# A change to a kernel

A Trainium2 kernel in raw Bass. Each change is traced through the code before it is run; then its result is given, and at the end why.

## The inputs

The reference program's inputs, by name, type and shape:

~~~text
x: float32 [4, 512, 128]
ctx_1024: float32 [4, 154, 128]
mask_Bx1xSxS2_ik1: int32 [4, 1, 512, 154]
L0_attn_Wk: float32 [128, 128]
L0_attn_Wq: float32 [128, 128]
L0_attn_Wv: float32 [128, 128]
L0_xattn_wq: float32 [128, 128]
L0_xattn_bq: float32 [128]
L0_xattn_wk: float32 [128, 128]
L0_xattn_bk: float32 [128]
L0_xattn_wv: float32 [128, 128]
L0_xattn_bv: float32 [128]
L0_xattn_wo: float32 [128, 128]
L0_xattn_bo: float32 [128]
L0_ffn_Wq: float32 [128, 128]
L0_ffn_bq: float32 [128]
L0_ffn_Wk: float32 [128, 128]
L0_ffn_bk: float32 [128]
L0_ffn_Wv: float32 [128, 128]
L0_ffn_bv: float32 [128]
L0_ffn_Wo: float32 [128, 128]
L0_ffn_bo: float32 [128]
L0_ffn_Wg: float32 [128, 8]
L0_ffn_bg: float32 [8]
L0_ffn_W1: float32 [8, 128, 512]
L0_ffn_b1: float32 [8, 512]
L0_ffn_W2: float32 [8, 512, 128]
L0_ffn_b2: float32 [8, 128]
L0_ffn_g1: float32 [128]
L0_ffn_be1: float32 [128]
L0_ffn_g2: float32 [128]
L0_ffn_be2: float32 [128]
~~~

## The kernel

This version passes the check below. Parts that the changes do not touch are left out, as marked.

~~~python
from contextlib import ExitStack
import numpy as np
import concourse.bass as bass
from concourse import mybir
F32 = mybir.dt.float32
F32R = mybir.dt.float32r
BF16 = mybir.dt.bfloat16
I32 = mybir.dt.int32
ALU = mybir.AluOpType
ACT = mybir.ActivationFunctionType
AX = mybir.AxisListType
P = 128
B = 4
S = 512
T = S // P
D = 128
H = 16
DH = D // H
HG = 4
G = H // HG
BLK = P // HG
KC = 154
KT0 = KC - P
NE = 8
FF = 512
FC = FF // P
NJ = NE * FC
Y_BANKS = (6, 7, 2, 3, 1, 0)
EPS = 1e-5
NEG = -1e30
SCALE_A = float(1.0 / np.sqrt(np.float32(D)))
SCALE_H = float(1.0 / np.sqrt(np.float32(DH)))
ROW_B1 = 0
ROW_XBQ, ROW_XBK, ROW_FBQ, ROW_FBK, ROW_G1, ROW_BE1 = range(NJ, NJ + 6)
NROWS = NJ + 6
COL_FBQR, COL_FBKR = NROWS, NROWS + 1
VEC_XBV, VEC_XBO, VEC_FBV, VEC_FBO, VEC_G2, VEC_BE2 = range(6)
def shape_constants():
# ... lines 39 to 60 left out
    cos = np.tile(np.cos(emb).T, (H, 1)).astype(np.float32)
    sin = np.tile(np.sin(emb).T, (H, 1)).astype(np.float32)
# ... lines 63 to 65 left out
    misc[:, 8:8 + T * NE] = np.tile(NE - np.arange(NE), T)[None, :]
    return dict(eye=eye, tri=tri, sel=sel, rep=rep, rot=rot, cos=cos, sin=sin, misc=misc)
class Own:
    def __init__(self, eng, sem, per):
        self.eng, self.sem, self.per, self.base, self.n = eng, sem, per, 0, 0
    def start(self, b):
        assert self.n in (0, self.per), (self.n, self.per)
        self.base, self.n = b * self.per, 0
    def inc(self, ins):
        self.n += 1
        return ins.then_inc(self.sem, 1)
    def wait(self):
        if self.n:
            self.eng.wait_ge(self.sem, self.base + self.n)
def build(nc, x, ctx_in, mask, w, consts, comb_dram, out):
    stack = ExitStack()
    with stack:
        def sb(name, shape, dt=F32):
            return stack.enter_context(nc.sbuf_tensor(name, shape, dt))
        def sem(name):
            return stack.enter_context(nc.semaphore(name))
# ... lines 87 to 106 left out
        w1 = sb("w1", [P, NE, FF])
        w2 = sb("w2", [P, NJ, D])
        b2 = sb("b2", [NE, D])
        rows = sb("rows", [NROWS, P])
        cols = sb("cols", [P, NROWS + 2])
# ... lines 112 to 137 left out
        khi = sb("khi", [P, S], F32R)
        klo = sb("klo", [P, S], F32R)
        qhi = sb("qhi", [P, S], F32R)
        qlo = sb("qlo", [P, S], F32R)
        kst = sb("kst", [P, G, S], F32R)
        ktail = sb("ktail", [P, G, P], F32R)
        qst = sb("qst", [P, G, S], F32R)
        q2st = sb("q2st", [P, G, S], F32R)
# ... lines 146 to 163 left out
        x1T = sb("x1T", [P, S])
        gt = sb("gt", [P, 10, T, NE])
        gs = sb("gs", [P, 8, T])
        comb = sb("comb", [P, T, NE])
        combT = sb("combT", [NE, S])
        hT = sb("hT", [P, 2, S])
        hhi = sb("hhi", [P, 2, S], F32R)
        rT = sb("rT", [P, S])
        wsp = [t[:].rearrange("p (m r) s -> p m r s", r=2) for t in (qst, q2st)]
        x1hi, x1lo = qhi, qlo
        hlo = [khi, klo]
        ys = [onT[:], r1[:].rearrange("p t d -> p (t d)")]
        outb = sb("outb", [P, T, D])
        bank = [stack.enter_context(nc.psum_tensor(f"bank{i}", [P, 512], F32)) for i in range(8)]
        k = {name: sem(name) for name in (
# ... lines 179 to 188 left out
            "f_proj", "f_rope", "f_full", "f_hi", "f_lo", "f_v", "f_st_mm", "f_qst0", "f_st", "f_s1", "f_max",
            "f_q2_mm", "f_q2", "f_s2", "f_exp", "f_av", "f_ot", "hat3b_ready", "r1_ready",
            "g_logits", "g_shift", "g_exp", "g_comb", "g_turned", "combT_ready", "comb_stored", "comb_loaded",
            "x1_split", "w_hi", "w_lo", "h_ready", "h_act", "h_hi", "h_hi_act", "h_lo", "y_part", "y_scaled", "b2_mm",
            "rT_begun", "rT_added", "r_turned", "x2b_ready",
            "out_ready", "out_stored",
            "act_own", "dve_own", "dve_front", "experts_loaded",
        )}
        def w_of(e, i):
            return w2[:, FC * e:FC * (e + 1), :].rearrange("p c d -> p (c d)") if i else w1[:, e, :]
        block = stack.enter_context(nc.Block())
        LN = 4
        @block.sync
# ... lines 202 to 229 left out
            def load_x(b):
                sp.dma_start(xin[:], x[bass.ds(b, 1)].rearrange("b (t p) d -> p (b t) d", p=P)).then_inc(k["x_loaded"], 16)
            def load_ctx(b):
                sp.dma_start(ctx[:, 0, :], ctx_in[bass.ds(b, 1), 0:P, :].rearrange("b k d -> (b k) d")).then_inc(k["ctx_loaded"], 16)
                sp.dma_start(ctx[0:KT0, 1, :], ctx_in[bass.ds(b, 1), P:KC, :].rearrange("b k d -> (b k) d")).then_inc(k["ctx_loaded"], 16)
            def load_mask(b):
                sp.dma_start(msk[:], mask[bass.ds(b, 1)].rearrange("b o (t p) k -> p (b o t) k", p=P)).then_inc(k["mask_loaded"], 16)
# ... lines 237 to 245 left out
            def results(b):
                sp.wait_ge(k["combT_ready"], b + 1)
                sp.dma_start(comb_dram, combT[:]).then_inc(k["comb_stored"], 16)
                sp.wait_ge(k["comb_stored"], b * 16 + 16)
                sp.dma_start(combB.rearrange("p e s -> p (e s)"),
                             comb_dram.rearrange("e s -> (e s)").partition_broadcast(P)).then_inc(k["comb_loaded"], 16)
                sp.wait_ge(k["out_ready"], b + 1)
                sp.dma_start(out[bass.ds(b, 1)].rearrange("b (t p) d -> p (b t) d", p=P), outb[:]).then_inc(k["out_stored"], 16)
# ... lines 254 to 264 left out
        def _(pool):
            for tile in (ktail, nm):
                pool.memset(tile[:].bitcast(F32), 0.0).then_inc(k["zeroed"], 1)
            for tile in (vx, vxt, vf):
                pool.memset(tile[:], 0.0).then_inc(k["zeroed"], 1)
            pool.memset(mTt[:], 0.0).then_inc(k["zeroed"], 1)
            pool.wait_ge(k["zeroed"], 6)
            pool.memset(vx[:, :, DH:DH + 1], 1.0).then_inc(k["zeroed"], 1)
            pool.memset(vf[:, :, :, DH:DH + 1], 1.0).then_inc(k["zeroed"], 1)
            pool.wait_ge(k["front_loaded"], 16 * N_FRONT_LOADS)
            def rstd_of(b, n):
                pool.wait_ge(k["ln_var"], b * LN + n + 1)
                pool.tensor_tensor(rstd[:], ve[:], exponent, ALU.pow).then_inc(k["ln_rstd"], 1)
            def batch(b, last):
                pool.wait_ge(k["a_done"], b + 1)
                pool.tensor_tensor(xab[:], xa[:], vecs[:, VEC_XBO, :].unsqueeze(1).to_broadcast([P, T, D]), ALU.add).then_inc(k["xab_ready"], 1)
                rstd_of(b, 1)
                rstd_of(b, 2)
                pool.tensor_tensor(x2b[:], x2[:], vecs[:, VEC_BE2, :].unsqueeze(1).to_broadcast([P, T, D]), ALU.add).then_inc(k["x2b_ready"], 1)
                pool.wait_ge(k["ln_hat"], T * (b * LN + 3))
                pool.tensor_tensor(hat3b[:], hat3[:], vecs[:, VEC_FBO, :].unsqueeze(1).to_broadcast([P, T, D]), ALU.add).then_inc(k["hat3b_ready"], 1)
                def w_low(e):
                    for i in range(2):
                        pool.wait_ge(k["w_hi"], 2 * (NE * b + e) + i + 1)
                        pool.tensor_tensor(wsp[i][:, 1, e % 2, :], w_of(e, i), wsp[i][:, 0, e % 2, :],
                                           ALU.subtract).then_inc(k["w_lo"], 1)
                def add_expert(e):
                    pool.wait_ge(k["y_scaled"], NE * b + e + 1)
                    if e:
                        pool.wait_ge(k["rT_added"], (NE - 1) * b + e)
                    else:
                        pool.wait_ge(k["rT_begun"], b + 1)
                    pool.tensor_tensor(rT[:], rT[:], ys[e % 2], ALU.add).then_inc(k["rT_added"], 1)
                pool.wait_ge(k["experts_loaded"], 32)
                w_low(0)
                w_low(1)
                rstd_of(b, 3)
                w_low(2)
                w_low(3)
                w_low(4)
                if not last:
                    rstd_of(b + 1, 0)
                w_low(5)
                add_expert(0)
                add_expert(1)
                w_low(6)
                add_expert(2)
                add_expert(3)
                add_expert(4)
                w_low(7)
                add_expert(5)
                add_expert(6)
                pool.wait_ge(k["end_var"], b + 1)
                pool.tensor_tensor(rstd[:], ve[:], exponent, ALU.pow).then_inc(k["end_rstd"], 1)
            rstd_of(0, 0)
            pool.wait_ge(k["loaded"], 16 * N_LOADS)
            with pool.Fori(0, B - 1) as b:
                batch(b, False)
            batch(B - 1, True)
        @block.scalar
        def _(act):
            own = Own(act, k["act_own"], ACT_STEPS)
            def ln_evac(b, n):
                act.wait_ge(k["ln_turned"], b * LN + n + 1)
                if n == 3:
                    for dst in (x1hi, x1T):
                        ins = act.activation(dst[:], bank[0][:], ACT.Identity, bias=cols[:, ROW_BE1:ROW_BE1 + 1],
                                             scale=cols[:, ROW_G1:ROW_G1 + 1])
                    ins.then_inc(k["ln_T"], 1)
                else:
                    act.activation(hatT[:], bank[0][:], ACT.Copy).then_inc(k["ln_T"], 1)
            def attention_out(b, n):
                act.wait_ge(k["on_turned"], 2 * b + n + 1)
                act.activation(onT[:], bank[0][:], ACT.Copy).then_inc(k["onT_ready"], 1)
            def front(b):
                ln_evac(b, 0)
                act.wait_ge(k["a_proj"], 3 * b + 1)
                act.activation(kTa[:], bank[1][:], ACT.Copy).then_inc(k["a_k"], 1)
                act.wait_ge(k["a_proj"], 3 * b + 3)
                act.activation(va[:].rearrange("p t d -> p (t d)"), bank[0][:], ACT.Copy).then_inc(k["a_v"], 1)
            def batch(b, last):
                own.start(b)
                for t in range(T):
                    act.wait_ge(k["a_max"], T * b + t + 1)
                    n = (t + 1) * P
                    act.activation(pa[:, t, 0:n], bank[4 + t][:, 0:n], ACT.Exp, bias=nmas[:, t:t + 1],
                                   scale=SCALE_A, accum_out=rsa[:, t:t + 1]).then_inc(k["a_probs"], 1)
                for t in range(T):
                    act.wait_ge(k["a_turned"], T * b + t + 1)
                    n = (t + 1) * P
                    act.activation(pTa[:, t, 0:n], bank[t][:, 0:n], ACT.Copy).then_inc(k["a_probsT"], 1)
                act.wait_ge(k["c_turned"], b + 1)
                act.activation(ctxT[:], bank[5][:, 0:KC], ACT.Copy).then_inc(k["ctxT_ready"], 1)
                act.wait_ge(k["m_turned"], b + 1)
                own.inc(act.activation(mT[:], bank[6][:].bitcast(BF16)[:, 0:S], ACT.Copy))
                act.activation(mTt[0:KT0, :], bank[7][0:KT0, :].bitcast(BF16)[:, 0:S], ACT.Copy).then_inc(k["mT_ready"], 1)
                act.wait_ge(k["x_proj"], 3 * b + 1)
                act.activation(khi[:, 0:KC], bank[1][:, 0:KC], ACT.Identity,
                               bias=cols[:, ROW_XBK:ROW_XBK + 1]).then_inc(k["x_khi"], 1)
                for i in range(2):
                    act.wait_ge(k["x_kst_mm"], 2 * b + i + 1)
# ... lines 366 to 374 left out
                def copy_xq2(g):
                    act.wait_ge(k["x_q2_mm"], G * b + g + 1)
                    act.activation(q2st[:, g, :], bank[g][:], ACT.Copy).then_inc(k["x_q2"], 1)
# ... lines 378 to 391 left out
                for i, hi in ((0, qhi), (1, khi)):
                    act.wait_ge(k["f_full"], 2 * b + i + 1)
                    act.activation(hi[:], rope_f[:, i, :], ACT.Copy).then_inc(k["f_hi"], 1)
                act.wait_ge(k["f_st_mm"], 2 * G * b + 2)
                act.activation(kst[:, 0, :], bank[ST_BANKS[1]][:], ACT.Identity, bias=ones_row).then_inc(k["f_st"], 1)
                def copy_stacks(g):
                    act.wait_ge(k["f_st_mm"], 2 * (G * b + g) + 1)
                    act.activation(qst[:, g, :], bank[ST_BANKS[2 * g]][:], ACT.Copy).then_inc(k["f_st"], 1)
                    act.wait_ge(k["f_st_mm"], 2 * (G * b + g) + 2)
                    act.activation(kst[:, g, :], bank[ST_BANKS[2 * g + 1]][:], ACT.Identity, bias=ones_row).then_inc(k["f_st"], 1)
                def copy_q2(g):
                    act.wait_ge(k["f_q2_mm"], G * b + g + 1)
                    act.activation(q2st[:, g, :], bank[q2_bank(g)][:], ACT.Copy).then_inc(k["f_q2"], 1)
                copy_stacks(1)
                copy_stacks(2)
                copy_q2(0)
                copy_stacks(3)
                for g in range(G):
                    for c in range(T):
                        for i in range(2):
# ... lines 412 to 415 left out
                            for q in range(2):
                                act.activation(px[:, c % 2, 2 * i + q, :], bank[4 + 2 * i + q][:],
                                               ACT.Exp, scale=SCALE_H).then_inc(k["f_exp"], 1)
                            if c == T - 1 and i == 0 and g + 1 < G:
                                copy_q2(g + 1)
                        if g and c == 0:
                            act.wait_ge(k["f_av"], T * G * b + g * T)
                            act.activation(ot[:, g - 1, :], bank[3][:], ACT.Copy).then_inc(k["f_ot"], 1)
                act.wait_ge(k["f_av"], T * G * (b + 1))
                act.activation(ot[:, G - 1, :], bank[3][:], ACT.Copy).then_inc(k["f_ot"], 1)
                def w_high(e, i):
                    if e >= 2 and i:
                        act.wait_ge(k["y_part"], NJ * b + FC * (e - 1))
                    act.activation(wsp[i][:, 0, e % 2, :], w_of(e, i), ACT.Copy).then_inc(k["w_hi"], 1)
                act.wait_ge(k["experts_loaded"], 32)
                for e in range(2):
                    w_high(e, 0)
                    w_high(e, 1)
                attention_out(b, 1)
                ln_evac(b, 3)
                act.wait_ge(k["g_shift"], b + 1)
                act.activation(gt[:, 1].rearrange("p t e -> p (t e)"), gt[:, 0].rearrange("p t e -> p (t e)"),
                               ACT.Exp).then_inc(k["g_exp"], 1)
                for j in range(NJ):
                    act.wait_ge(k["h_ready"], NJ * b + j + 1)
                    if j >= 2:
                        act.wait_ge(k["h_lo"], NJ * b + j - 1)
                    act.activation(hT[:, j % 2, :], bank[4 + j % 2][:], ACT.Gelu,
                                   bias=cols[:, ROW_B1 + j:ROW_B1 + j + 1]).then_inc(k["h_act"], 1)
                    if j in HI_ON_ACT:
                        act.wait_ge(k["y_part"], NJ * b + j - 1)
                        act.activation(hhi[:, j % 2, :], bank[4 + j % 2][:], ACT.Gelu,
                                       bias=cols[:, ROW_B1 + j:ROW_B1 + j + 1]).then_inc(k["h_hi_act"], 1)
                    if j == COMB_AT:
                        act.wait_ge(k["g_turned"], b + 1)
                        act.activation(combT[:], bank[0][0:NE, :], ACT.Copy).then_inc(k["combT_ready"], 1)
                    e, c = divmod(j - 1 - FC, FC)
                    if e >= 0 and e + 2 < NE and c < 2:
                        w_high(e + 2, c)
                if not last:
                    front(b + 1)
                assert own.n == ACT_STEPS
# ... lines 458 to 463 left out
        def _(dve):
# ... lines 465 to 469 left out
            def ln_stats(own, ready, src):
                for t in range(T):
                    own.inc(dve.bn_stats(stats[:, t, :], src[:, t, :]))
                ln_moments(own, ready)
            def ln_moments(own, ready):
                own.wait()
                own.inc(dve.tensor_tensor(lnw[:, 0, :], stats[:, :, 1], stats[:, :, 4], ALU.add))
                own.inc(dve.tensor_tensor(lnw[:, 1, :], stats[:, :, 1], stats[:, :, 4], ALU.subtract))
                own.inc(dve.tensor_tensor(lnw[:, 2, :], stats[:, :, 2], stats[:, :, 5], ALU.add))
                own.wait()
                own.inc(dve.tensor_tensor(lnw[:, 3, :], lnw[:, 1, :], lnw[:, 1, :], ALU.mult))
                own.inc(dve.tensor_scalar(lnw[:, 4, :], lnw[:, 2, :], 1.0 / D, EPS, ALU.mult, ALU.add))
                own.inc(dve.tensor_scalar(mean[:], lnw[:, 0, :], 0.5, None, ALU.mult))
                own.wait()
                dve.scalar_tensor_tensor(ve[:], lnw[:, 3, :], 0.25, lnw[:, 4, :], ALU.mult, ALU.add).then_inc(ready, 1)
            def ln_rows(src, dst, ready):
                for t in range(T):
                    dve.tensor_scalar(dst[:, t, :], src[:, t, :], mean[:, t:t + 1], rstd[:, t:t + 1],
                                      ALU.subtract, ALU.mult).then_inc(ready, 1)
            def layer_norm(b, n, src, dst):
                ln_stats(own, k["ln_var"], src)
                dve.wait_ge(k["ln_rstd"], b * LN + n + 1)
                ln_rows(src, dst, k["ln_hat"])
            def bc(v):
                return vecs[:, v, :].unsqueeze(1).to_broadcast([P, T, D])
            def normalise_heads(b, n):
                for t in range(T):
                    dve.wait_ge(k["o_turned"], T * (2 * b + n) + t + 1)
                    heads = bank[4 + t][:].rearrange("p (h c) -> p h c", c=BLK)
                    own.inc(dve.reciprocal(rs[:, t, :].unsqueeze(2), heads[:, :, DH:DH + 1]))
                    own.wait()
                    dve.tensor_tensor(on[:, t, :].rearrange("p (h d) -> p h d", d=DH), heads[:, :, 0:DH],
                                      rs[:, t, :].unsqueeze(2).to_broadcast([P, H, DH]), ALU.mult).then_inc(k["on_ready"], 1)
            front = Own(dve, k["dve_front"], FRONT_STEPS)
            def front_stats(b, t):
                if t == 0:
                    front.start(b)
                    dve.wait_ge(k["x_loaded"], 16 * b + 16)
                front.inc(dve.bn_stats(stats[:, t, :], xin[:, t, :]))
            def front_moments(b):
                ln_moments(front, k["ln_var"])
            def front_rows(b):
                dve.wait_ge(k["ln_rstd"], b * LN + 1)
                ln_rows(xin, hat, k["ln_hat"])
            def front_queries(b):
                dve.wait_ge(k["a_proj"], 3 * b + 2)
                dve.tensor_copy(qTa[:], bank[2][:]).then_inc(k["a_q"], 1)
            def front_maxima(b):
                for t in range(T):
                    dve.wait_ge(k["a_scores"], T * b + t + 1)
                    front.inc(dve.tensor_reduce(nma[:, t:t + 1], bank[4 + t][:, 0:(t + 1) * P], AX.X, ALU.max, negate=True))
                    front.wait()
                    dve.tensor_scalar(nmas[:, t:t + 1], nma[:, t:t + 1], SCALE_A, None, ALU.mult).then_inc(k["a_max"], 1)
                assert front.n == FRONT_STEPS, front.n
            def batch(b, last):
# ... lines 525 to 581 left out
                for i in range(2):
# ... lines 583 to 587 left out
                    dve.wait_ge(k["f_rope"], 2 * (2 * b + i + 1))
                    dve.tensor_tensor(rope_f[:, i, :], rope_t[:, 2 * i, :], rope_t[:, 2 * i + 1, :], ALU.add).then_inc(k["f_full"], 1)
                    dve.wait_ge(k["f_full"], 2 * b + i + 1)
                for i, hi, lo in ((0, qhi, qlo), (1, khi, klo)):
                    dve.wait_ge(k["f_hi"], 2 * b + i + 1)
                    dve.tensor_tensor(lo[:], rope_f[:, i, :], hi[:], ALU.subtract).then_inc(k["f_lo"], 1)
                dve.wait_ge(k["f_st_mm"], 2 * G * b + 1)
                dve.tensor_copy(qst[:, 0, :], bank[ST_BANKS[0]][:]).then_inc(k["f_qst0"], 1)
                def row_maxima(g, t):
                    for hh in range(HG):
                        dve.wait_ge(k["f_s1"], H * T * b + (g * T + t) * HG + hh + 1)
                        dve.tensor_reduce(nm[:, t, g, BLK * hh:BLK * hh + 1], bank[s1_bank(g, t, hh)][:],
                                          AX.X, ALU.max, negate=True).then_inc(k["f_max"], 1)
# ... lines 601 to 605 left out
                dve.tensor_tensor(vf[:].rearrange("p t h c -> p (t h) c")[:, :, 0:DH],
                                  bank[3][:].rearrange("p (n d) -> p n d", d=DH),
                                  vecs[:, VEC_FBV, :].unsqueeze(1).to_broadcast([P, T, D]).rearrange("p t (h d) -> p t h d", d=DH),
                                  ALU.add).then_inc(k["f_v"], 1)
                for g in range(1, G):
                    for t in range(2 if g == 1 else 1, T):
# ... lines 612 to 618 left out
                                          hat3b[:].rearrange("p t d -> p (t d)"), ALU.add))
                own.wait()
                layer_norm(b, 3, r1, hat)
                dve.wait_ge(k["ln_T"], LN * b + LN)
                dve.tensor_tensor(x1lo[:], x1T[:], x1hi[:], ALU.subtract).then_inc(k["x1_split"], 1)
                def split_h(j):
                    dve.wait_ge(k["h_act"], NJ * b + j + 1)
                    if j >= 2:
                        dve.wait_ge(k["y_part"], NJ * b + j - 1)
                    on_act = len([i for i in HI_ON_ACT if i <= j])
                    if j in HI_ON_ACT:
                        dve.wait_ge(k["h_hi_act"], len(HI_ON_ACT) * b + on_act)
                    else:
                        dve.tensor_copy(hhi[:, j % 2, :], hT[:, j % 2, :]).then_inc(k["h_hi"], 1)
                        dve.wait_ge(k["h_hi"], (NJ - len(HI_ON_ACT)) * b + j + 1 - on_act)
                    dve.tensor_tensor(hlo[j % 2][:], hT[:, j % 2, :], hhi[:, j % 2, :], ALU.subtract).then_inc(k["h_lo"], 1)
                def scale_expert(e):
                    dve.wait_ge(k["y_part"], NJ * b + FC * (e + 1))
                    if e == 0:
                        dve.wait_ge(k["comb_loaded"], 16 * b + 16)
                    if e >= 2:
                        dve.wait_ge(k["rT_added"], (NE - 1) * b + e - 1)
                    dve.tensor_tensor(ys[e % 2], bank[Y_BANKS[e % len(Y_BANKS)]][:], combB[:, e, :],
                                      ALU.mult).then_inc(k["y_scaled"], 1)
                flat = lambda i: gt[:, i]
                per_token = lambda i: gs[:, i, :].unsqueeze(2).to_broadcast([P, T, NE])
# ... lines 645 to 648 left out
                own.inc(dve.reduce_max(gs[:, 0, :], flat(2), AX.X))
                own.wait()
                dve.tensor_tensor(flat(0), flat(2), per_token(0), ALU.subtract).then_inc(k["g_shift"], 1)
                split_h(0)
                dve.wait_ge(k["g_exp"], b + 1)
                left = 1
                for i in range(2):
                    m, r, eq, hit = 1 + 2 * i, 2 + 2 * i, 3 + 3 * i, 4 + 3 * i
                    own.inc(dve.reduce_max(gs[:, m, :], flat(left), AX.X))
                    own.wait()
                    own.inc(dve.tensor_tensor(flat(eq), flat(left), per_token(m), ALU.is_equal))
                    split_h(3 * i + 1)
                    own.wait()
                    own.inc(dve.tensor_tensor(flat(5 + i * 4), flat(eq), rank, ALU.mult))
                    own.wait()
                    own.inc(dve.reduce_max(gs[:, r, :], flat(5 + i * 4), AX.X))
                    split_h(3 * i + 2)
                    own.wait()
                    own.inc(dve.tensor_tensor(flat(hit), flat(5 + i * 4), per_token(r), ALU.is_equal))
                    split_h(3 * i + 3)
                    own.wait()
                    if i == 0:
                        own.inc(dve.scalar_tensor_tensor(flat(8), flat(hit), -4.0, flat(1), ALU.mult, ALU.add))
# ... lines 672 to 677 left out
                own.inc(dve.reciprocal(gs[:, 6, :], gs[:, 5, :]))
                own.wait()
                dve.tensor_tensor(comb[:], flat(3), per_token(6), ALU.mult).then_inc(k["g_comb"], 1)
                for j in range(7, NJ):
                    split_h(j)
                    if j == COMB_AT + 4:
                        dve.wait_ge(k["b2_mm"], b + 1)
                        dve.tensor_tensor(rT[:], bank[1][:], x1T[:], ALU.add).then_inc(k["rT_begun"], 1)
                    if j in SCALE_AT:
                        scale_expert(SCALE_AT.index(j))
                    if j in FRONT_STATS_AT and not last:
                        front_stats(b + 1, FRONT_STATS_AT.index(j))
                    if j == FRONT_MOMENTS_AT and not last:
                        front_moments(b + 1)
                    if j == FRONT_ROWS_AT and not last:
                        front_rows(b + 1)
                scale_expert(NE - 1)
                if not last:
                    front_queries(b + 1)
# ... lines 697 to 706 left out
                dve.wait_ge(k["x2b_ready"], b + 1)
                dve.tensor_tensor(outb[:], outb[:], x2b[:], ALU.add).then_inc(k["out_ready"], 1)
                assert own.n == DVE_STEPS, own.n
            for t in range(T):
# ... lines 711 to 738 left out
        def _(pe):
            pe.wait_ge(k["front_loaded"], 16 * N_FRONT_LOADS)
            def keep_warm(n, i):
                for _ in range(n):
                    pe.matmul(bank[i][:], eye_r[:], sel_r[:, 0].rearrange("p g q -> p (g q)"), start=True, stop=True)
            def turn_rows(b, n, src, wait=True):
                for t in range(T):
                    pe.wait_ge(k["ln_hat"], T * (b * LN + n) + t + 1)
                    ins = pe.transpose(bank[0][:, t * P:(t + 1) * P], src[:, t, :], eye[:])
                ins.then_inc(k["ln_turned"], 1)
                if wait:
                    pe.wait_ge(k["ln_T"], b * LN + n + 1)
            def attention_out(b, n, wo):
                for t in range(T):
                    for g in range(G):
                        ins = pe.transpose(bank[4 + t][:, g * P:(g + 1) * P], ot[:, g, t * P:(t + 1) * P], eye[:])
                    ins.then_inc(k["o_turned"], 1)
                for t in range(T):
                    pe.wait_ge(k["on_ready"], T * (2 * b + n) + t + 1)
                    ins = pe.transpose(bank[0][:, t * P:(t + 1) * P], on[:, t, :], eye[:])
                ins.then_inc(k["on_turned"], 1)
                pe.wait_ge(k["onT_ready"], 2 * b + n + 1)
                for t in range(T):
                    ins = pe.matmul(bank[1][:, t * D:(t + 1) * D], onT[:, t * P:(t + 1) * P], wo, start=True, stop=True)
                ins.then_inc(k["o_proj"], 1)
            def blk(hh):
                return slice(BLK * hh, BLK * (hh + 1))
            def front_turn(b):
                turn_rows(b, 0, hat, wait=False)
            def front_keys_queries(b):
                pe.wait_ge(k["ln_T"], b * LN + 1)
                pe.matmul(bank[1][:], wa[:, 0, :], hatT[:], start=True, stop=True).then_inc(k["a_proj"], 1)
                pe.matmul(bank[2][:], wa[:, 1, :], hatT[:], start=True, stop=True).then_inc(k["a_proj"], 1)
            def front_values(b):
                for t in range(T):
                    ins = pe.matmul(bank[0][:, t * D:(t + 1) * D], hatT[:, t * P:(t + 1) * P], wa[:, 2, :], start=True, stop=True)
                ins.then_inc(k["a_proj"], 1)
            def front_scores(b):
                pe.wait_ge(k["a_k"], b + 1)
                pe.wait_ge(k["a_q"], b + 1)
                for t in range(T):
                    n = (t + 1) * P
                    pe.matmul(bank[4 + t][:, 0:n], qTa[:, t * P:(t + 1) * P], kTa[:, 0:n], start=True, stop=True)
                    pe.matmul(bank[4 + t][:, t * P:n], eye_b[:], tri_b[:], start=False, stop=True,
                              skip_group_check=True).then_inc(k["a_scores"], 1)
            def batch(b, last):
# ... lines 785 to 825 left out
                def x_mask(t, i):
                    pe.matmul(bank[i][:, 0:2 * KC], eye_b[:], mb[:, t, :].unsqueeze(1).to_broadcast([P, 2, KC]),
                              start=True, stop=True, skip_group_check=True)
# ... lines 829 to 865 left out
                def x_sums(g):
                    acc = bank[1 + 2 * (g % 2)]
                    pe.wait_ge(k["x_exp"], H * b + HG * (g + 1))
                    pe.wait_ge(k["x_expt"], G * b + g + 1)
                    if g >= 2:
                        pe.wait_ge(k["ot_ready"], G * b + g - 1)
                    for hh in range(HG):
                        pe.matmul(acc[blk(hh), :], vx[:, HG * g + hh, :], px[:, g % 2, hh, :], start=True,
                                  stop=False, skip_group_check=True)
                    pe.matmul(acc[:], vxt[:, g, :], pxt[:, g % 2, :], start=False, stop=True,
                              skip_group_check=True).then_inc(k["x_av"], 1)
# ... lines 877 to 904 left out
                def stack_part(g, i):
                    if g == 3 and i == 0:
                        pe.wait_ge(k["f_st"], (2 * G - 1) * b + 3)
                    ins = pe.matmul(bank[ST_BANKS[2 * g + i // 2]][:], sel_r[:, i, g, :], (qhi, qlo, khi, klo)[i][:],
                                    start=(i % 2 == 0), stop=(i % 2 == 1))
                    if i % 2:
                        ins.then_inc(k["f_st_mm"], 1)
                def wait_slot(c):
                    if c >= RING:
                        step = RING_ORDER[c - RING]
                        if len(step) == 1:
                            pe.wait_ge(k["f_q2"], G * b + step[0] + 1)
                        else:
                            g, t, hh = step
                            pe.wait_ge(k["f_max"], H * T * b + (g * T + t) * HG + hh + 1)
                def s1(g, t, hh):
                    wait_slot(RING_ORDER.index((g, t, hh)))
                    if g and hh == 0:
                        keep_warm(1, s1_bank(g, t, hh))
                    pe.matmul(bank[s1_bank(g, t, hh)][:], qst[blk(hh), g, t * P:(t + 1) * P], kst[blk(hh), g, :],
                              start=True, stop=True).then_inc(k["f_s1"], 1)
                def q2(g):
                    wait_slot(RING_ORDER.index((g,)))
                    pe.wait_ge(k["f_max"], H * T * b + (g + 1) * H)
                    dst = bank[q2_bank(g)]
                    pe.matmul(dst[:], sel_r[:, 0, g, :], qhi[:], start=True, stop=False, skip_group_check=True)
                    pe.matmul(dst[:], sel_r[:, 1, g, :], qlo[:], start=False, stop=False, skip_group_check=True)
                    for t in range(T):
                        ins = pe.matmul(dst[:, t * P:(t + 1) * P], nm[:, t, g, :], eye_r[:], start=False,
                                        stop=(t == T - 1), skip_group_check=True)
                    ins.then_inc(k["f_q2_mm"], 1)
                def s2(g, c, i):
                    n = (g * T + c) * 2 + i
                    if n >= 2:
                        pe.wait_ge(k["f_exp"], H * T * b + 2 * (n - 1))
                    for q in range(2):
                        hh = 2 * i + q
                        ins = pe.matmul(bank[4 + hh][:], kst[blk(hh), g, c * P:(c + 1) * P], q2st[blk(hh), g, :],
                                        start=True, stop=True)
                    ins.then_inc(k["f_s2"], 1)
                def sums_of(n):
                    g, c = divmod(n, T)
                    pe.wait_ge(k["f_exp"], H * T * b + (n + 1) * HG)
                    if c == 0 and g:
                        pe.wait_ge(k["f_ot"], G * b + g)
                    for hh in range(HG):
                        ins = pe.matmul(bank[3][blk(hh), :], vf[:, c, HG * g + hh, :], px[:, c % 2, hh, :],
                                        start=(c == 0), stop=(c == T - 1), skip_group_check=True)
                    ins.then_inc(k["f_av"], 1)
# ... lines 954 to 1005 left out
                turn_rows(b, 3, hat, wait=False)
                keep_warm(4, 3)
                pe.wait_ge(k["ln_T"], (b + 1) * LN)
                def up(j):
                    e, c = divmod(j, FC)
                    if j >= 2:
                        pe.wait_ge(k["h_act"], NJ * b + j - 1)
                    if j - 2 in HI_ON_ACT:
                        pe.wait_ge(k["h_hi_act"], len(HI_ON_ACT) * b + HI_ON_ACT.index(j - 2) + 1)
                    if c == 0:
                        pe.wait_ge(k["w_lo"], 2 * (NE * b + e) + 1)
                    hi, lo = (wsp[0][:, i, e % 2, c * P:(c + 1) * P] for i in range(2))
                    dst = bank[4 + j % 2][:]
                    pe.matmul(dst, hi, x1hi[:], start=True, stop=False)
                    pe.matmul(dst, lo, x1hi[:], start=False, stop=False)
                    if j == 0:
                        pe.wait_ge(k["x1_split"], b + 1)
                    pe.matmul(dst, hi, x1lo[:], start=False, stop=True).then_inc(k["h_ready"], 1)
                def down(j):
                    e, c = divmod(j, FC)
                    if c == 0:
                        pe.wait_ge(k["w_lo"], 2 * (NE * b + e) + 2)
                        if e == 4:
                            pe.wait_ge(k["rT_begun"], b + 1)
                        if e >= len(Y_BANKS):
                            pe.wait_ge(k["y_scaled"], NE * b + e - len(Y_BANKS) + 1)
                    pe.wait_ge(k["h_lo"], NJ * b + j + 1)
                    hi, lo = (wsp[1][:, i, e % 2, c * P:(c + 1) * P] for i in range(2))
                    dst = bank[Y_BANKS[e % len(Y_BANKS)]][:]
                    pe.matmul(dst, hi, hhi[:, j % 2, :], start=(c == 0), stop=False)
                    pe.matmul(dst, lo, hhi[:, j % 2, :], start=False, stop=False)
                    pe.matmul(dst, hi, hlo[j % 2][:], start=False, stop=(c == FC - 1)).then_inc(k["y_part"], 1)
                for t in range(T):
                    ins = pe.matmul(bank[1][:, t * NE:(t + 1) * NE], x1T[:, t * P:(t + 1) * P], wg[:], start=True, stop=True)
                ins.then_inc(k["g_logits"], 1)
                for j in range(NJ + 2):
# ... lines 1042 to 1045 left out
                    if j == NJ and not last:
                        front_turn(b + 1)
                    if j == NJ + 1 and not last:
                        front_keys_queries(b + 1)
                    if j >= 2:
                        down(j - 2)
                    if j == COMB_AT:
# ... lines 1053 to 1056 left out
                    if j == COMB_AT + 3:
                        pe.wait_ge(k["combT_ready"], b + 1)
                        pe.matmul(bank[1][:], b2[:], combT[:], start=True, stop=True).then_inc(k["b2_mm"], 1)
                if not last:
                    front_values(b + 1)
                pe.wait_ge(k["rT_added"], (NE - 1) * (b + 1))
                for t in range(T):
                    pe.matmul(bank[3][:, t * P:(t + 1) * P], rT[:, t * P:(t + 1) * P], eye[:], start=(t == 0),
                              stop=False, skip_group_check=True)
                pe.wait_ge(k["y_scaled"], NE * (b + 1))
                for t in range(T):
                    ins = pe.matmul(bank[3][:, t * P:(t + 1) * P], ys[(NE - 1) % 2][:, t * P:(t + 1) * P], eye[:],
# ... lines 1069 to 1084 left out
            with pe.Fori(0, B - 1) as b:
                batch(b, False)
            batch(B - 1, True)
HI_ON_ACT = (7, 8, 19, 20, 23, 24, 27, 28, 30, 31)
WARM_LN1, WARM_LN2, WARM_LN3 = 14, 14, 14
WARM_GELU = 5
WARM_ROPE = 16
FRONT_STATS_AT, FRONT_MOMENTS_AT, FRONT_ROWS_AT = (10, 11, 12, 14), 15, 17
COMB_AT = 9
SCALE_AT = (18, 19, 20, 21, 23, 26, 30)
RING = 3
N_FRONT_LOADS = 6
N_LOADS = 16 + 6 + 7
ACT_STEPS = 1
DVE_STEPS = 69
FRONT_STEPS = 14
RING_ORDER = [(0, t, hh) for t in range(T) for hh in range(HG)]
# ... lines 1102 to 1104 left out
ST_BANKS = (4, 5, 6, 7, 4, 5, 6, 7)
def s1_bank(g, t, hh):
    return RING_ORDER.index((g, t, hh)) % RING
def q2_bank(g):
    return RING_ORDER.index((g,)) % RING
_WEIGHTS = [
# ... lines 1111 to 1115 left out
def kernel(**inputs):
# ... lines 1117 to 1121 left out
    def given(name, a):
        a = np.ascontiguousarray(a)
        arrays[f"in_{name}"] = a
        return nc.dram_tensor(f"in_{name}", a.shape, _mybir.dt.from_np(a.dtype), kind="ExternalInput").ap()
# ... lines 1126 to 1130 left out
    comb = nc.dram_tensor("gate_weights", (NE, S), F32, kind="Internal").ap()
    out = nc.dram_tensor("out_0", (B, S, D), F32, kind="ExternalOutput").ap()
# ... lines 1133 to 1136 left out
~~~

## The check

Each version is built for the chip and then run in the instruction-level simulator with its race detector on. The run must end, and the outputs must be finite and agree with the reference within bounds. A version can fail by a data race, a semaphore race, a deadlock, NaN or inf, wrong values, a read of memory that it has not written, or a refusal by the build. The simulator fills memory that was never written with NaN and refuses most reads of bytes that still belong to an earlier tile. The race detector takes semaphore waits and drains, with what follows from them, as order. Queue order serves between TensorE's matmuls and transposes, except in the row-tile case below; on another engine it does not order a compute instruction's write after an earlier compute instruction's read, whatever the distance. It also counts as data races, when nothing orders them, two engines on one PSUM bank and 32-partition quadrant, reads included; two matmuls from different row tiles of one tiling mode into one bank and quadrant; and two Pool instructions in which different Q7 cores both read or both write the same 16 partitions, the cores being counted from each operand's start partition. A wait on an engine's compute instruction covers its earlier compute instructions. Most reads of SBUF or PSUM bytes last written under another tensor's name are refused, padding included.

## Change 1, to the kernel above

~~~diff
--- before.py
+++ after.py
@@ -25,7 +25,7 @@
 FF = 512
 FC = FF // P
 NJ = NE * FC
-Y_BANKS = (6, 7, 2, 3, 1, 0)
+Y_BANKS = (6, 7, 2)
 EPS = 1e-5
 NEG = -1e30
 SCALE_A = float(1.0 / np.sqrt(np.float32(D)))
@@ -167,11 +167,7 @@
         comb = sb("comb", [P, T, NE])
         combT = sb("combT", [NE, S])
         hT = sb("hT", [P, 2, S])
-        hhi = sb("hhi", [P, 2, S], F32R)
         rT = sb("rT", [P, S])
-        wsp = [t[:].rearrange("p (m r) s -> p m r s", r=2) for t in (qst, q2st)]
-        x1hi, x1lo = qhi, qlo
-        hlo = [khi, klo]
         ys = [onT[:], r1[:].rearrange("p t d -> p (t d)")]
         outb = sb("outb", [P, T, D])
         bank = [stack.enter_context(nc.psum_tensor(f"bank{i}", [P, 512], F32)) for i in range(8)]
@@ -189,13 +185,11 @@
             "f_proj", "f_rope", "f_full", "f_hi", "f_lo", "f_v", "f_st_mm", "f_qst0", "f_st", "f_s1", "f_max",
             "f_q2_mm", "f_q2", "f_s2", "f_exp", "f_av", "f_ot", "hat3b_ready", "r1_ready",
             "g_logits", "g_shift", "g_exp", "g_comb", "g_turned", "combT_ready", "comb_stored", "comb_loaded",
-            "x1_split", "w_hi", "w_lo", "h_ready", "h_act", "h_hi", "h_hi_act", "h_lo", "y_part", "y_scaled", "b2_mm",
+            "h_ready", "h_act", "y_part", "y_scaled", "b2_mm",
             "rT_begun", "rT_added", "r_turned", "x2b_ready",
             "out_ready", "out_stored",
             "act_own", "dve_own", "dve_front", "experts_loaded",
         )}
-        def w_of(e, i):
-            return w2[:, FC * e:FC * (e + 1), :].rearrange("p c d -> p (c d)") if i else w1[:, e, :]
         block = stack.enter_context(nc.Block())
         LN = 4
         @block.sync
@@ -283,11 +277,6 @@
                 pool.tensor_tensor(x2b[:], x2[:], vecs[:, VEC_BE2, :].unsqueeze(1).to_broadcast([P, T, D]), ALU.add).then_inc(k["x2b_ready"], 1)
                 pool.wait_ge(k["ln_hat"], T * (b * LN + 3))
                 pool.tensor_tensor(hat3b[:], hat3[:], vecs[:, VEC_FBO, :].unsqueeze(1).to_broadcast([P, T, D]), ALU.add).then_inc(k["hat3b_ready"], 1)
-                def w_low(e):
-                    for i in range(2):
-                        pool.wait_ge(k["w_hi"], 2 * (NE * b + e) + i + 1)
-                        pool.tensor_tensor(wsp[i][:, 1, e % 2, :], w_of(e, i), wsp[i][:, 0, e % 2, :],
-                                           ALU.subtract).then_inc(k["w_lo"], 1)
                 def add_expert(e):
                     pool.wait_ge(k["y_scaled"], NE * b + e + 1)
                     if e:
@@ -295,25 +284,11 @@
                     else:
                         pool.wait_ge(k["rT_begun"], b + 1)
                     pool.tensor_tensor(rT[:], rT[:], ys[e % 2], ALU.add).then_inc(k["rT_added"], 1)
-                pool.wait_ge(k["experts_loaded"], 32)
-                w_low(0)
-                w_low(1)
                 rstd_of(b, 3)
-                w_low(2)
-                w_low(3)
-                w_low(4)
                 if not last:
                     rstd_of(b + 1, 0)
-                w_low(5)
-                add_expert(0)
-                add_expert(1)
-                w_low(6)
-                add_expert(2)
-                add_expert(3)
-                add_expert(4)
-                w_low(7)
-                add_expert(5)
-                add_expert(6)
+                for e in range(NE - 1):
+                    add_expert(e)
                 pool.wait_ge(k["end_var"], b + 1)
                 pool.tensor_tensor(rstd[:], ve[:], exponent, ALU.pow).then_inc(k["end_rstd"], 1)
             rstd_of(0, 0)
@@ -327,10 +302,8 @@
             def ln_evac(b, n):
                 act.wait_ge(k["ln_turned"], b * LN + n + 1)
                 if n == 3:
-                    for dst in (x1hi, x1T):
-                        ins = act.activation(dst[:], bank[0][:], ACT.Identity, bias=cols[:, ROW_BE1:ROW_BE1 + 1],
-                                             scale=cols[:, ROW_G1:ROW_G1 + 1])
-                    ins.then_inc(k["ln_T"], 1)
+                    act.activation(x1T[:], bank[0][:], ACT.Identity, bias=cols[:, ROW_BE1:ROW_BE1 + 1],
+                                   scale=cols[:, ROW_G1:ROW_G1 + 1]).then_inc(k["ln_T"], 1)
                 else:
                     act.activation(hatT[:], bank[0][:], ACT.Copy).then_inc(k["ln_T"], 1)
             def attention_out(b, n):
@@ -423,14 +396,6 @@
                             act.activation(ot[:, g - 1, :], bank[3][:], ACT.Copy).then_inc(k["f_ot"], 1)
                 act.wait_ge(k["f_av"], T * G * (b + 1))
                 act.activation(ot[:, G - 1, :], bank[3][:], ACT.Copy).then_inc(k["f_ot"], 1)
-                def w_high(e, i):
-                    if e >= 2 and i:
-                        act.wait_ge(k["y_part"], NJ * b + FC * (e - 1))
-                    act.activation(wsp[i][:, 0, e % 2, :], w_of(e, i), ACT.Copy).then_inc(k["w_hi"], 1)
-                act.wait_ge(k["experts_loaded"], 32)
-                for e in range(2):
-                    w_high(e, 0)
-                    w_high(e, 1)
                 attention_out(b, 1)
                 ln_evac(b, 3)
                 act.wait_ge(k["g_shift"], b + 1)
@@ -439,19 +404,12 @@
                 for j in range(NJ):
                     act.wait_ge(k["h_ready"], NJ * b + j + 1)
                     if j >= 2:
-                        act.wait_ge(k["h_lo"], NJ * b + j - 1)
+                        act.wait_ge(k["y_part"], NJ * b + j - 1)
                     act.activation(hT[:, j % 2, :], bank[4 + j % 2][:], ACT.Gelu,
                                    bias=cols[:, ROW_B1 + j:ROW_B1 + j + 1]).then_inc(k["h_act"], 1)
-                    if j in HI_ON_ACT:
-                        act.wait_ge(k["y_part"], NJ * b + j - 1)
-                        act.activation(hhi[:, j % 2, :], bank[4 + j % 2][:], ACT.Gelu,
-                                       bias=cols[:, ROW_B1 + j:ROW_B1 + j + 1]).then_inc(k["h_hi_act"], 1)
                     if j == COMB_AT:
                         act.wait_ge(k["g_turned"], b + 1)
                         act.activation(combT[:], bank[0][0:NE, :], ACT.Copy).then_inc(k["combT_ready"], 1)
-                    e, c = divmod(j - 1 - FC, FC)
-                    if e >= 0 and e + 2 < NE and c < 2:
-                        w_high(e + 2, c)
                 if not last:
                     front(b + 1)
                 assert own.n == ACT_STEPS
@@ -619,19 +577,6 @@
                                           hat3b[:].rearrange("p t d -> p (t d)"), ALU.add))
                 own.wait()
                 layer_norm(b, 3, r1, hat)
-                dve.wait_ge(k["ln_T"], LN * b + LN)
-                dve.tensor_tensor(x1lo[:], x1T[:], x1hi[:], ALU.subtract).then_inc(k["x1_split"], 1)
-                def split_h(j):
-                    dve.wait_ge(k["h_act"], NJ * b + j + 1)
-                    if j >= 2:
-                        dve.wait_ge(k["y_part"], NJ * b + j - 1)
-                    on_act = len([i for i in HI_ON_ACT if i <= j])
-                    if j in HI_ON_ACT:
-                        dve.wait_ge(k["h_hi_act"], len(HI_ON_ACT) * b + on_act)
-                    else:
-                        dve.tensor_copy(hhi[:, j % 2, :], hT[:, j % 2, :]).then_inc(k["h_hi"], 1)
-                        dve.wait_ge(k["h_hi"], (NJ - len(HI_ON_ACT)) * b + j + 1 - on_act)
-                    dve.tensor_tensor(hlo[j % 2][:], hT[:, j % 2, :], hhi[:, j % 2, :], ALU.subtract).then_inc(k["h_lo"], 1)
                 def scale_expert(e):
                     dve.wait_ge(k["y_part"], NJ * b + FC * (e + 1))
                     if e == 0:
@@ -649,7 +594,6 @@
                 own.inc(dve.reduce_max(gs[:, 0, :], flat(2), AX.X))
                 own.wait()
                 dve.tensor_tensor(flat(0), flat(2), per_token(0), ALU.subtract).then_inc(k["g_shift"], 1)
-                split_h(0)
                 dve.wait_ge(k["g_exp"], b + 1)
                 left = 1
                 for i in range(2):
@@ -657,15 +601,12 @@
                     own.inc(dve.reduce_max(gs[:, m, :], flat(left), AX.X))
                     own.wait()
                     own.inc(dve.tensor_tensor(flat(eq), flat(left), per_token(m), ALU.is_equal))
-                    split_h(3 * i + 1)
                     own.wait()
                     own.inc(dve.tensor_tensor(flat(5 + i * 4), flat(eq), rank, ALU.mult))
                     own.wait()
                     own.inc(dve.reduce_max(gs[:, r, :], flat(5 + i * 4), AX.X))
-                    split_h(3 * i + 2)
                     own.wait()
                     own.inc(dve.tensor_tensor(flat(hit), flat(5 + i * 4), per_token(r), ALU.is_equal))
-                    split_h(3 * i + 3)
                     own.wait()
                     if i == 0:
                         own.inc(dve.scalar_tensor_tensor(flat(8), flat(hit), -4.0, flat(1), ALU.mult, ALU.add))
@@ -678,19 +619,16 @@
                 own.inc(dve.reciprocal(gs[:, 6, :], gs[:, 5, :]))
                 own.wait()
                 dve.tensor_tensor(comb[:], flat(3), per_token(6), ALU.mult).then_inc(k["g_comb"], 1)
-                for j in range(7, NJ):
-                    split_h(j)
-                    if j == COMB_AT + 4:
-                        dve.wait_ge(k["b2_mm"], b + 1)
-                        dve.tensor_tensor(rT[:], bank[1][:], x1T[:], ALU.add).then_inc(k["rT_begun"], 1)
-                    if j in SCALE_AT:
-                        scale_expert(SCALE_AT.index(j))
-                    if j in FRONT_STATS_AT and not last:
-                        front_stats(b + 1, FRONT_STATS_AT.index(j))
-                    if j == FRONT_MOMENTS_AT and not last:
-                        front_moments(b + 1)
-                    if j == FRONT_ROWS_AT and not last:
-                        front_rows(b + 1)
+                if not last:
+                    for t in range(T):
+                        front_stats(b + 1, t)
+                    front_moments(b + 1)
+                dve.wait_ge(k["b2_mm"], b + 1)
+                dve.tensor_tensor(rT[:], bank[1][:], x1T[:], ALU.add).then_inc(k["rT_begun"], 1)
+                if not last:
+                    front_rows(b + 1)
+                for e in range(NE - 1):
+                    scale_expert(e)
                 scale_expert(NE - 1)
                 if not last:
                     front_queries(b + 1)
@@ -1006,35 +944,21 @@
                 turn_rows(b, 3, hat, wait=False)
                 keep_warm(4, 3)
                 pe.wait_ge(k["ln_T"], (b + 1) * LN)
+                pe.wait_ge(k["experts_loaded"], 32)
                 def up(j):
                     e, c = divmod(j, FC)
                     if j >= 2:
                         pe.wait_ge(k["h_act"], NJ * b + j - 1)
-                    if j - 2 in HI_ON_ACT:
-                        pe.wait_ge(k["h_hi_act"], len(HI_ON_ACT) * b + HI_ON_ACT.index(j - 2) + 1)
-                    if c == 0:
-                        pe.wait_ge(k["w_lo"], 2 * (NE * b + e) + 1)
-                    hi, lo = (wsp[0][:, i, e % 2, c * P:(c + 1) * P] for i in range(2))
-                    dst = bank[4 + j % 2][:]
-                    pe.matmul(dst, hi, x1hi[:], start=True, stop=False)
-                    pe.matmul(dst, lo, x1hi[:], start=False, stop=False)
-                    if j == 0:
-                        pe.wait_ge(k["x1_split"], b + 1)
-                    pe.matmul(dst, hi, x1lo[:], start=False, stop=True).then_inc(k["h_ready"], 1)
+                    pe.matmul(bank[4 + j % 2][:], w1[:, e, c * P:(c + 1) * P], x1T[:], start=True,
+                              stop=True).then_inc(k["h_ready"], 1)
                 def down(j):
                     e, c = divmod(j, FC)
                     if c == 0:
-                        pe.wait_ge(k["w_lo"], 2 * (NE * b + e) + 2)
-                        if e == 4:
-                            pe.wait_ge(k["rT_begun"], b + 1)
                         if e >= len(Y_BANKS):
                             pe.wait_ge(k["y_scaled"], NE * b + e - len(Y_BANKS) + 1)
-                    pe.wait_ge(k["h_lo"], NJ * b + j + 1)
-                    hi, lo = (wsp[1][:, i, e % 2, c * P:(c + 1) * P] for i in range(2))
-                    dst = bank[Y_BANKS[e % len(Y_BANKS)]][:]
-                    pe.matmul(dst, hi, hhi[:, j % 2, :], start=(c == 0), stop=False)
-                    pe.matmul(dst, lo, hhi[:, j % 2, :], start=False, stop=False)
-                    pe.matmul(dst, hi, hlo[j % 2][:], start=False, stop=(c == FC - 1)).then_inc(k["y_part"], 1)
+                    pe.wait_ge(k["h_act"], NJ * b + j + 1)
+                    pe.matmul(bank[Y_BANKS[e % len(Y_BANKS)]][:], w2[:, FC * e + c, :], hT[:, j % 2, :], start=(c == 0),
+                              stop=(c == FC - 1)).then_inc(k["y_part"], 1)
                 for t in range(T):
                     ins = pe.matmul(bank[1][:, t * NE:(t + 1) * NE], x1T[:, t * P:(t + 1) * P], wg[:], start=True, stop=True)
                 ins.then_inc(k["g_logits"], 1)
@@ -1046,6 +970,7 @@
                     if j == NJ and not last:
                         front_turn(b + 1)
                     if j == NJ + 1 and not last:
+                        pe.wait_ge(k["y_scaled"], NE * b + 6)
                         front_keys_queries(b + 1)
                     if j >= 2:
                         down(j - 2)
@@ -1085,13 +1010,10 @@
             with pe.Fori(0, B - 1) as b:
                 batch(b, False)
             batch(B - 1, True)
-HI_ON_ACT = (7, 8, 19, 20, 23, 24, 27, 28, 30, 31)
 WARM_LN1, WARM_LN2, WARM_LN3 = 14, 14, 14
 WARM_GELU = 5
 WARM_ROPE = 16
-FRONT_STATS_AT, FRONT_MOMENTS_AT, FRONT_ROWS_AT = (10, 11, 12, 14), 15, 17
 COMB_AT = 9
-SCALE_AT = (18, 19, 20, 21, 23, 26, 30)
 RING = 3
 N_FRONT_LOADS = 6
 N_LOADS = 16 + 6 + 7
~~~

### Trace

1. Diff hunks, in order.
- `Y_BANKS` becomes (6, 7, 2).
- `hhi`, `wsp`, `x1hi/x1lo`, `hlo`, `w_of` and the semaphores `x1_split`, `w_hi`, `w_lo`, `h_hi`, `h_hi_act`, `h_lo` go.
- Pool: `w_low` and its `experts_loaded` wait go; `add_expert(0..6)` runs after `rstd_of(b + 1, 0)`.
- ACT: `ln_evac` n == 3 writes only `x1T`; `w_high` and its `experts_loaded` wait go; the Gelu waits on `y_part` instead of `h_lo`.
- DVE: the `ln_T` wait, the `x1lo` subtraction and every `split_h` go; the order is now gating, front stats and moments, `rT`, front rows, scales 0..7.
- PE: `experts_loaded` wait added; `up` and `down` are one fp32 matmul each; the `rT_begun` and `w_lo` waits go; `y_scaled >= NE*b + 6` is added before `front_keys_queries`.
- Placement constants go.

2. Operands. `w1[:, e, c*P:(c+1)*P]` is [128,128] F32, `x1T` is [128,512] F32 and the output is one bank of 512 fp32. `w2[:, FC*e+c, :]` is [128,128] and `hT[:, j%2, :]` is [128,512]. `w2` was flattened as (c d) before, so column block c is the same chunk. Both pairs are fp32 without a split, so precision does not fall. One matmul with start and stop forms an `up` group; `down` has start at c=0 and stop at c=3. Each of these banks holds one open group at a time, so no second start clears its bits.

3. Who writes the weights before PE reads them? The new PE wait of 32 covers the load semaphore that Pool and ACT used. The DMA lines themselves are left out.

4. Gelu ring. PE trip j is taken as `up(j)` for j < NJ, then `down(j-2)`; the line calling `up` is left out.
- j=0,1: up writes banks 4,5 and ACT writes hT 0,1. ACT's `h_ready` wait covers PE's earlier instructions, so previous-batch reads of `hT` are done.
- j=2: up waits `h_act` 1 (Gelu 0 has left bank 4), down(0) waits `h_act` 1. ACT Gelu 2 waits `h_ready` 3 and `y_part` 1, so hT slot 0 has been read.
- j=14: up waits `h_act` 13; down(12) waits `h_act` 13; Gelu 14 waits `y_part` 13.
- j=31: Gelu waits `y_part` 30, reached in trip 31 itself, after up(31). j=33: down(31) waits `h_act` 32.
ACT never needs a PE instruction queued behind one that waits for that Gelu, so this ring closes.

5. Y banks. Expert e uses 6,7,2,6,7,2,6,7. Expert 3 starts in trip 14 and waits `y_scaled` 1; expert 5 waits 3; expert 7 waits 5. Each is exactly the scale of the bank's previous user. Does this deadlock in trip 14? `scale_expert(0)` needs `y_part` 4 (trip 5), `comb_loaded`, and the earlier DVE work. That includes `b2_mm`, issued in trip 12 after `combT_ready`, which ACT raises at j=9 from `g_turned`. Trip 12 precedes trip 14, and the comb DMAs wait for `combT_ready`, the second also for `comb_stored`. No cycle there.

6. DVE also meets front stats and rows before scale 0. `front_stats` waits `x_loaded` for b+1. The SP lines ordering `load_x` are left out, but DVE formerly met that wait ahead of scale 0 as well. Gating no longer depends on any Gelu, so `g_comb` reaches PE's trip 9. `front_rows` waits `ln_rstd`; Pool's `rstd_of(b+1,0)` waits only `front_moments`' `ln_var`, before any `add_expert`. Had `add_expert(0)` come first, there would be a cycle; it does not.

7. Does `front_rows(b+1)` overwrite `hat` while PE still transposes layer 3? DVE has passed `b2_mm`, a PE instruction later than those transposes, and a wait covers earlier ones. Closed by `dve.wait_ge(k["b2_mm"], b + 1)`. `stats`, `ve` and `mean`: Pool's read of `ve` precedes `ln_rstd`, waited on in `layer_norm(b,3)`. DVE's own `ln_rows` read `mean` and `rstd`; `front.wait()` after bn_stats covers them before `mean` is written, and Pool's `ln_var` wait covers `rstd`.

8. The removed `ln_T` wait on DVE guarded its reads of `x1T`. The remaining read is in the `rT` add. PE waits `ln_T >= (b+1)*LN` before all expert work and then raises `b2_mm`, which DVE awaits. The order follows through PE. The add also reads bank 1, written by `b2_mm` itself.

9. Bank 1 next gets `front_keys_queries`. DVE's read there precedes its `y_scaled` increments, so the wait for 6 covers it. Bank 2 was last used by expert 5, whose scale is increment 6. The wait is reachable: experts 0..5 finish down(23) in trip 25, well before trip 33, and Pool's adds follow each scale. Bank 0 for `front_turn`: ACT's `combT` read ended before `combT_ready`, waited on in trip 12; no expert uses bank 0 now.

10. `ys`. Scale 0 writes `onT`, last read by PE's o_proj, which precedes `y_part`. Scale 1 writes `r1`, read by DVE's own layer norm 3; those instructions raised `ln_hat`, PE waited on it, and DVE waited on PE. Scale 2 waits `rT_added` 7b+1, scale 7 waits 7b+6, each the add freeing its slot. Pool add 0 waits `rT_begun`; add 6 waits `rT_added` 7b+6. PE then waits 7(b+1) before reading `rT`.

11. Banks 6 and 7 into the next batch: `front_scores` waits `a_q`, raised by DVE after scales 6 and 7. Banks 4 and 5 are covered by `a_k`, after all Gelus. Bank 3 holds the final sum, and no expert uses it now.

12. Removed waits for reuse. `qst`, `q2st`, `khi`, `klo`, `qhi`, `qlo` lose accessors; what remains are attention reads on PE and DVE's reads of `khi` and `qhi` that form `klo` and `qlo`, and later writers wait on later PE increments, directly or through another engine. `x1T` is rewritten after `ln_turned`, which follows `ln_hat` and all previous `up` matmuls.

13. Counters. `split_h` had no `own.inc`, so DVE_STEPS 69 stays. Front gives 4+3+3+4 = 14. `own.wait()` still stands between every dependent gating pair printed; part of that chain and the warm-up matmuls' banks are left out. Any unseen mention of a removed name would fail at once, but none is printed.

14. Weighing. No printed line shows a race, cycle or wrong operand. The riskiest access is `front_keys_queries` writing banks 1 and 2, closed by `pe.wait_ge(k["y_scaled"], NE * b + 6)`; next is the earlier write of `hat`, closed by the `b2_mm` wait. The forecast is that the version passes, with residual doubt in the omitted lines.

Verdict before the run: it passes the check (chance of passing: 89 in 100).

### Result

The version passed the check. It also gave the right result on a Trainium2 chip.

## Why change 1 passed

A near version failed with a data race:

~~~text
PsumBankConflict: PSUM bank conflict (core 0): PE WRITE(bank0) and the earlier DVE READ(bank0) both use PSUM bank 0, partitions 0-31, and nothing orders them: the earlier instruction is DVE instruction #273 and engine PE is only synchronized with DVE instructions through #269.
Prior Instruction I-1967 : DVE TensorTensor wait:S[rT_added]>=R[DVE_tmp_1964] out=[dt.float32@r1_set:[[512, 128], [1, 512]]] in=[dt.float32@bank0_set:[[512, 128], [1, 512]], dt.float32@px_set+2560:[[4096, 128], [1, 512]]] op=AluOpType.mult  update:S[y_scaled]++1
[cut]
~~~

From that version to this one:

~~~diff
--- before.py
+++ after.py
@@ -26,5 +26,5 @@
 FC = FF // P
 NJ = NE * FC
-Y_BANKS = (6, 7, 2, 3, 1, 0)
+Y_BANKS = (6, 7, 2)
 EPS = 1e-5
 NEG = -1e30
@@ -955,6 +955,4 @@
                     e, c = divmod(j, FC)
                     if c == 0:
-                        if e == 4:
-                            pe.wait_ge(k["rT_begun"], b + 1)
                         if e >= len(Y_BANKS):
                             pe.wait_ge(k["y_scaled"], NE * b + e - len(Y_BANKS) + 1)
@@ -973,4 +971,5 @@
                         front_turn(b + 1)
                     if j == NJ + 1 and not last:
+                        pe.wait_ge(k["y_scaled"], NE * b + 6)
                         front_keys_queries(b + 1)
                     if j >= 2:
~~~

The easiest place to break is where the next batch's front reuses expert banks while DVE may still be scaling. The deciding rule is in the checker's terms and on the PSUM page: two engines on one bank and quadrant need an order.

With six entries, expert 5 landed in bank 0. The message shows its scale: DVE #273, multiply, reads bank 0, writes `r1`, which is `ys[1]`. PE's last `y_scaled` wait in the expert loop was for expert 7 and covered two scales. That fits the message: scales 1 to 5 are #269 to #273, and PE is synchronized through #269. The PE write is not named; it is likely the `front_turn(b + 1)` transposes at `j == NJ`, whose `ln_hat` waits are met by `front_rows`, which DVE issues before any scale.

`Y_BANKS = (6, 7, 2)` removes DVE's expert reads from bank 0; ACT's `combT` read there is covered by `combT_ready`. Expert 5 now uses bank 2, which `front_keys_queries` writes. Expert 7's wait covers only five scales, so `pe.wait_ge(k["y_scaled"], NE * b + 6)` orders scale 5 before that write. Three banks without this wait were not run. With six banks the wait would come too late for `front_turn`, one trip earlier (not run).

The trace in hindsight. The forecast was right. Step 9 decided it: no expert uses bank 0, and the wait for six scales covers expert 5's read of bank 2 and the `rT` add's read of bank 1. Step 5's waits recount as 1, 3 and 5, so expert 7 alone would leave scale 5 uncovered. 

Steps 3, 4, 6 and 13 rested partly on left-out lines: the loads, the call to `up`, `load_x` ordering, and parts of the gating. Step 12's claim on later writers of the stacks was brief. The pass settles these for the checker, including step 5's deadlock question and step 13's removed names; the chip run gave the right result.

To carry over. When a rotation over PSUM banks is shortened or its waits are moved, recompute the last user of each bank and check that the next phase's first write there waits for that user's read, not merely for the last reuse inside the loop.
